# A change to a kernel

A Trainium2 kernel in raw Bass. Each change is traced through the code before it is run; then its result is given, and at the end why.

## The inputs

The reference program's inputs, by name, type and shape:

~~~text
L0_attn_x: float32 [8, 1024, 256]
L0_attn_Mq: float32 [256, 512]
L0_attn_Mk: float32 [256, 512]
L0_attn_Mv: float32 [256, 256]
L0_ffn_w_gate: float32 [704, 256]
L0_ffn_w_up: float32 [704, 256]
L0_ffn_w_down: float32 [256, 704]
L1_attn_w_qkv: float32 [256, 768]
L1_attn_b_qkv: float32 [768]
L1_attn_g_q: float32 [16]
L1_attn_be_q: float32 [16]
L1_attn_g_k: float32 [16]
L1_attn_be_k: float32 [16]
L1_attn_w_proj: float32 [256, 256]
L1_attn_b_proj: float32 [256]
L1_ffn_W: float32 [256, 256]
L1_ffn_b: float32 [256]
L1_ffn_R: float32 [8, 256]
L1_ffn_A: float32 [8, 16, 256]
L1_ffn_B: float32 [8, 256, 16]
~~~

## The kernel

This version passes the check below. Parts that the changes do not touch are left out, as marked.

~~~python
from contextlib import ExitStack
import numpy as np
import concourse.bass as bass
from concourse import mybir
F32 = mybir.dt.float32
F16 = mybir.dt.float16
BF16 = mybir.dt.bfloat16
I32 = mybir.dt.int32
U32 = mybir.dt.uint32
ALU = mybir.AluOpType
ACT = mybir.ActivationFunctionType
AXX = mybir.AxisListType.X
NB = 8
NT = 8
D = 256
FI = 704
FH = FI // 2
EPS = 1e-5
EXPMASK = 0x7F800000
# ... lines 20 to 25 stand in the diff
    def __init__(self, nc, ctx):
        self.nc, self.ctx = nc, ctx
        self.engines = ("pe", "act", "dve", "pool", "sp")
        self.lanes = {s: {e: [] for e in self.engines} for s in ("load", "a", "b")}
# ... lines 30 to 38 left out
    def op(self, engine, stage, waits, call, *args, cost=None, **more):
        token = self.token_of(f"{engine}_{stage}", 1)
        if cost is None:
            n = max(int(np.prod(v.shape[1:])) for v in (*args, *more.values()) if isinstance(v, bass.AP))
            cost = 0.06 + n * {"act": 0.83, "dve": 1.04, "pool": 2.2}[engine] / 1000
        self.lanes[self.lane][engine].append(
            ([t for t in waits if t is not None], call, args, more, token, 1, cost, DELAY[engine]))
        return token
    def dma(self, stage, waits, transfers, engine="sp"):
        waits = [t for t in waits if t is not None]
        for pair in transfers:
            token = self.token_of(f"dma_{stage}", 16)
            self.lanes[self.lane][engine].append((waits, self.nc.sync.dma_start, pair, {}, token, 16, 0.05, 2.5))
            waits = []
# ... lines 53 to 59 left out
    def merge(self):
        now = dict.fromkeys(self.engines, 0.0)
        ends = {(name, 0): 0.0 for name in self.sems}
        at = {(s, e): 0 for s in self.lanes for e in self.engines}
# ... lines 64 to 72 left out
        def ready(s, e, item):
# ... lines 74 to 115 left out
        assert all(head(s, e) is None for s, e in at)
        self.model = now
    def replay(self, engine, handle):
        todo, at = self.todo[engine], 0
        seen, register = {}, None
        while at < len(todo):
# ... lines 122 to 146 left out
            at = stop + 1
    def run(self, handle, item, seen):
        waits, call, args, more, (name, _), step = item[:6]
        for token in waits:
# ... lines 151 to 154 left out
def build(nc, a, out):
    with ExitStack() as ctx:
        q = Queue(nc, ctx)
        V, S, P, T = nc.vector, nc.scalar, nc.gpsimd, nc.tensor
# ... lines 159 to 173 stand in the diff
        gb = sb("gb", [128, 4])
        half = sb("half", [128, 1])
        halfp = sb("halfp", [1, 2])
        iota = sb("iota", [128, 8])
        fl = sb("fl", [128, 16])
        flag = sb("flag", [1, 1], I32)
        x = [sb(f"x{i}", [128, NT, D]) for i in range(2)]
        def region(name, size):
            big = sb(name, [128, size], mybir.dt.uint8)
            def view(at, shape, dt=F32):
                n = int(np.prod(shape)) * (4 if dt == F32 else 2)
                assert at + n <= size
                v = big[:, at:at + n].bitcast(dt)
# ... lines 187 to 190 left out
        K = 1024
        ua = region("ua", 52 * K)
        sh = ua(36 * K, [16, 512], F16).rearrange("p (w l j) n -> p w l j n", w=2, l=2)
        qa = ua(0, [8, 512], F16)
        qb = ua(8 * K, [8, 512], F16)
        ka = ua(16 * K, [8, 512], F16)
        vv = ua(24 * K, [8, 256])
        vs = [ua((32 + i) * K, [8, 32]) for i in range(4)]
# ... lines 199 to 206 stand in the diff
        hilo = [ub((12 + 4 * i) * K, [2048], F16).rearrange("p (w l g n) -> p w l g n", w=2, l=2, g=2) for i in range(2)]
# ... lines 208 to 214 stand in the diff
        zz = sb("zz", [128, 8])
        rz = sb("rz", [128, 8])
        st, ag, var, rstd, am, sc, rs = ({s_: sb(f"{n}{s_}", sh_) for s_ in "ab"} for n, sh_ in (
            ("st", [128, NT, 6]), ("ag", [128, NT, 2]), ("var", [128, NT]), ("rstd", [128, NT]),
            ("am", [128, 64]), ("sc", [128, 64]), ("rs", [128, 64])))
        small = sb("small", [128, 512])
        nm16 = sb("nm16", [64, 2, 128], F16)
        idx = sb("idx", [128, NT, 8], U32)
        pa = ctx.enter_context(nc.psum_tensor("pa", [128, 2048], F32))
        pva = ctx.enter_context(nc.psum_tensor("pva", [128, 512], F32))
        pb = ctx.enter_context(nc.psum_tensor("pb", [128, 1024], F32))
        pvb = ctx.enter_context(nc.psum_tensor("pvb", [128, 512], F32))
        scr = nc.dram_tensor("scr", [2, 2, 2, 256, 1024], F16, kind="Internal").ap()
        class Ring:
            def __init__(self, areas):
                self.areas, self.free, self.at = areas, [None] * len(areas), -1
            def take(self):
                self.at = (self.at + 1) % len(self.areas)
                return self.at, self.areas[self.at], self.free[self.at]
        rings = {"a": Ring([pva[:, :], *(pa[:, 512 * i:512 * i + 512] for i in range(4))]),
                 "b": Ring([pvb[:, :], pb[:, 0:512], pb[:, 512:1024]])}
        def r2(w):
            return w.rearrange("(k p) n -> p k n", p=128)
        def rows(v):
            return v.rearrange("(a n) -> a n", a=1).to_broadcast([128, v.shape[0]])
        def mm(stage, waits, dst, w, m, start=True, stop=True, trans=False, shared=False):
            n = int(np.prod(m.shape[1:]))
            cost = n * (4 if w.dtype == F32 and not trans else 1) / (4 if w.shape[1] <= 32 else 1) / 2400 + 0.03
            more = {"is_transpose": True} if trans else {}
# ... lines 244 to 256 stand in the diff
        def load_x(b, waits):
            xin[b % 2] = q.dma(f"x{b % 2}", waits, [(x[b % 2][:, :, :], tiles_of(b))])
# ... lines 259 to 266 stand in the diff
        for c, name in enumerate(("g_q", "be_q", "g_k", "be_k")):
            for h in range(8):
                ld.append((
                    gb[16 * h:16 * h + 16, c:c + 1], a["L1_attn_" + name].rearrange("(n a) -> n a", a=1)))
        for e in range(8):
            ld.append((small[16 * e:16 * e + 16, 0:256], a["L1_ffn_A"][e]))
        ld.append((small[0:8, 256:512], a["L1_ffn_R"]))
        weights_in = q.dma("weights", [], ld)
        m0 = q.op("pool", "const", [], P.memset, ident[:, :], 0.0)
        ident_in = q.op("pool", "const", [m0], P.affine_select,
            out=ident[:, :], in_=ident[:, :], compare_op=ALU.not_equal, fill=1.0, base=0,
            pattern=[[-1, 128]], channel_multiplier=1)
        half_in = q.op("pool", "const", [], P.memset, half[:, :], -0.5)
        q.op("pool", "const", [], P.memset, halfp[:, :], 0.5)
        for e in range(8):
# ... lines 282 to 292 stand in the diff
            am_, sc_, rs_ = am[s_], sc[s_], rs[s_]
            def blk(v):
                return v.rearrange("p (b s) -> p b s", s=16)
            def wide(v):
                return v[0:rn, 0:nb].unsqueeze(2).to_broadcast([rn, nb, 16])
            k1 = q.op("dve", "quant_" + s_, [*waits, *tmp_free], V.tensor_reduce,
                am_[0:rn, 0:nb], blk(src), AXX, ALU.max, apply_absolute_value=True)
            k2 = q.op("dve", "quant_" + s_, [k1], V.tensor_scalar,
                sc_[0:rn, 0:nb], am_[0:rn, 0:nb], 1.0 / 6.0, 1e-12, ALU.mult, ALU.max)
            k3 = q.op("dve", "quant_" + s_, [k2], V.reciprocal, rs_[0:rn, 0:nb], sc_[0:rn, 0:nb])
            k4 = q.op("dve", "quant_" + s_, [k3], V.tensor_scalar,
                rs_[0:rn, 0:nb], rs_[0:rn, 0:nb], NUDGE, None, ALU.mult)
            k5 = q.op("dve", "quant_" + s_, [k4], V.tensor_tensor, blk(t0), blk(src), wide(rs_), ALU.mult)
            k6 = q.op("dve", "quant_" + s_, [k5], V.tensor_scalar,
                t1.bitcast(I32), t0.bitcast(I32), EXPMASK, None, ALU.bitwise_and)
            k7 = q.op("dve", "quant_" + s_, [k6], V.tensor_scalar, t1, t1, 1.0, MAGIC, ALU.max, ALU.mult)
            k8 = q.op("dve", "quant_" + s_, [k7], V.tensor_tensor, t2, t0, t1, ALU.add)
            k9 = q.op("dve", "quant_" + s_, [k8], V.tensor_tensor, t0, t2, t1, ALU.subtract)
            eng = V if last == "dve" else P
            return q.op(last, "quantised_" + s_, [k9], eng.tensor_tensor, blk(dst), blk(t0), wide(sc_), ALU.mult)
        def prep():
            ring = rings["b"]
# ... lines 315 to 326 stand in the diff
                    row[0:rn, 0:cols], src[n0:n0 + rn, :])])
                d = quant("b", row[0:rn, 0:cols], out_[0:rn, 0:cols], cols,
                                     (t0[0:rn, 0:cols], t1[0:rn, 0:cols], row[0:rn, 0:cols]),
                                     [t_in], [free_mid[n % 2]], rn=rn)
                free_in[n % 2] = d
                for c0 in range(0, cols, 128):
# ... lines 333 to 339 stand in the diff
                row = tq[4 * (n0 // 128)]
                t_in = q.dma(f"wrow{n0 // 128}", [free_in[n0 // 128]], [(
                    row[:, 0:256], a["L1_ffn_W"][n0:n0 + 128, :])])
# ... lines 343 to 356 stand in the diff
                for o in range(2) for e in range(8)])
# ... lines 358 to 374 stand in the diff
            p4, w1 = small[0:1, 0:64], small[0:1, 64:128]
            b0 = q.dma("gbrow", [t], [(
                p4[:, 16 * c:16 * c + 16], a["L1_attn_" + name].rearrange("(a n) -> a n", a=1))
                for c, name in enumerate(("g_q", "be_q", "g_k", "be_k"))])
            b1 = None
            for n, (c, d_) in enumerate(((0, 2), (0, 3), (1, 2), (1, 3))):
                b1 = q.op("dve", "bound1", [b0], V.tensor_tensor,
                    w1[:, 16 * n:16 * n + 16], p4[:, 16 * c:16 * c + 16], p4[:, 16 * d_:16 * d_ + 16], ALU.mult)
            b2 = q.op("dve", "bound1", [b1], V.tensor_reduce, fl[0:1, 8:9], w1[:, 0:16], AXX, ALU.max, apply_absolute_value=True)
            b3 = q.op("dve", "bound1", [b1], V.tensor_reduce, fl[0:1, 9:10], w1[:, 48:64], AXX, ALU.add, apply_absolute_value=True)
            b4 = q.op("dve", "bound1", [b1], V.tensor_tensor, w1[:, 16:48], w1[:, 16:48], w1[:, 16:48], ALU.mult)
            b5 = q.op("dve", "bound1", [b4], V.tensor_reduce,
                fl[0:1, 10:12], w1[:, 16:48].rearrange("p (a b) -> p a b", a=2), AXX, ALU.add)
            b6 = q.op("pool", "bound1", [b5], P.tensor_tensor, fl[0:1, 10:12], fl[0:1, 10:12], halfp[0:1, 0:2], ALU.pow)
            b7 = q.op("dve", "bound1", [b6], V.tensor_reduce, fl[0:1, 12:13], fl[0:1, 10:12], AXX, ALU.add)
# ... lines 390 to 395 left out
            F["b"]["region"] = [t, ring.free[i], d]
        ready = {}
        ln_b = [None]
        F = {s_: {"xh": [], "xT": [], "region": [], "oT": [], "nmax": [None] * 32} for s_ in "ab"}
        F["a"]["x"] = x_of_a
        def layernorm(s_, xb, xh, waits):
            for t in range(NT):
                s1 = q.op("dve", "ln_" + s_, waits[t], V.bn_stats, st[s_][:, t, :], xb[:, t, :])
                s2 = q.op("dve", "ln_" + s_, [s1], V.bn_aggr, ag[s_][:, t, :], st[s_][:, t, :])
            s3 = q.op("pool", "ln_" + s_, [s2, half_in], P.tensor_scalar,
                var[s_][:, :], ag[s_][:, :, 1], EPS, None, ALU.add)
            s4 = q.op("pool", "ln_" + s_, [s3], P.tensor_tensor,
                rstd[s_][:, :], var[s_][:, :], half[:, 0:1].to_broadcast([128, NT]), ALU.pow)
            toks = []
            for t in range(NT):
# ... lines 411 to 417 stand in the diff
                ar = area.rearrange("p (k t c) -> p k t c", k=2, t=2)
                for t in range(2):
# ... lines 420 to 430 stand in the diff
            last_x = [None] * NT
            vt = []
            for tp in range(4):
# ... lines 434 to 444 stand in the diff
            nmax_free = F["a"]["nmax"]
            def project(hf):
                for jp in range(4):
# ... lines 448 to 460 stand in the diff
            def fill(hf, parts_in, waits):
                fns = []
                for par in range(2):
                    for dst, r0, w, l in ((qa, 0, 0, 0), (qa, 64, 0, 0), (ka, 0, 1, 0), (ka, 64, 1, 1), (qb, 0, 0, 1), (qb, 64, 0, 1)):
                        fns.append((
                            dst[r0:r0 + 64, par::2, :], sh[64 * par:64 * par + 64, w, l, :, :]))
                tk = q.dma(f"fill0_{hf}", [parts_in, *waits], fns)
                sh_free[0] = tk
                return tk
            def scores(g, c, area, waits):
                o = 128 * (g % 4)
                for w_, qq in ((0, qa), (1, qb)):
                    for jh in range(2):
                        tk = mm("s0", waits, area[:, 512 * jh:512 * jh + 512], ka[:, c, o:o + 128],
# ... lines 475 to 498 left out
            def finish(g, tk):
                oT = oTs["a"]
# ... lines 501 to 548 left out
            F["a"]["region"] = [lastp, s_last]
            F["a"]["xh"] = [lastp]
            return last_x
        def ffn0(b, xb, last_x):
            ring, xT = rings["a"], xTs["a"]
            toks = layernorm("a", xb, xha, [[t] for t in last_x])
            reg = F["a"]["region"]
            dq = []
            for hf in range(2):
                xf = xha[:, 4 * hf:4 * hf + 4, :].rearrange("p t d -> p (t d)")
                dq.append(quant("a", xf, xf, 1024, tqa, [toks[4 * hf + 3], *reg]))
# ... lines 560 to 566 stand in the diff
            def gate_up(t):
                h = hh[t % 2]
                up = []
                for hv in range(2):
                    areas = []
# ... lines 572 to 622 stand in the diff
            out_ = down(NT - 1, hq)
            add(NT - 1, *out_)
            tk = out_[0]
            F["a"]["xh"] = F["a"]["region"] = [tk]
            return res
        def heads(b, xb, last_x):
            ring, xT = rings["b"], xTs["b"]
            toks = layernorm("b", xb, xhb, [[t] for t in last_x])
            ln_b[0] = toks[-1]
            reg = F["b"]["region"]
            xt = to_T("b", xhb, toks)
            tr_free, f_free, hl_free = [None, None], [None, None], [None, None]
            v_in = None
            def columns(n):
                return small[:, 64 * n:64 * n + 64]
            def norm(tp):
                nonlocal v_in
                qk, sq, _ = tqn[tp % 2]
                for t in range(2):
# ... lines 642 to 658 stand in the diff
                h = q.op("act", "hsq", [b1], S.activation, sq, qk, ACT.Square)
                h = q.op("dve", "hn", [h], V.tensor_reduce, v, sg, AXX, ALU.add)
                h = q.op("dve", "hn", [h], V.tensor_scalar, v, v, 1.0 / 16, EPS, ALU.mult, ALU.add)
                h = q.op("dve", "hn", [h], V.tensor_scalar, y.bitcast(I32), v.bitcast(I32), -0.5, float(0x5F3759DF),
                         ALU.mult, ALU.add)
                for _ in range(3):
                    h = q.op("dve", "hn", [h], V.tensor_tensor, w, y, y, ALU.mult)
                    h = q.op("dve", "hn", [h], V.scalar_tensor_tensor, w, w, -0.5, v, ALU.mult, ALU.mult)
                    h = q.op("dve", "hn", [h], V.scalar_tensor_tensor, y, w, 1.5, y, ALU.add, ALU.mult)
# ... lines 668 to 670 left out
            def spill(tp, h):
                qk, _, fq = tqn[tp % 2]
                qg = qk.rearrange("p (g d) -> p g d", d=16)
                h = q.op("dve", "hn", [h], V.tensor_tensor, qg, qg, wide(columns(4 * (tp % 2) + 2)), ALU.mult)
                hl = hilo[tp % 2]
                for w_ in range(2):
                    i, area, free = ring.take()
                    ar = area.rearrange("p (g t c) -> p g t c", g=2, t=2)
# ... lines 679 to 683 left out
                    k1 = ring.free[i] = q.op("act", "affine", [tr_free[tp % 2], f_free[tp % 2], ready["gb"]], S.activation,
                                             f, area, ACT.Identity, scale=gb[:, 2 * w_:2 * w_ + 1],
                                             bias=gb[:, 2 * w_ + 1:2 * w_ + 2])
# ... lines 687 to 695 left out
            for tp in range(4):
                nxt = norm(tp + 1) if tp < 3 else None
                k3 = spill(tp, h)
                h = nxt
            F["b"]["region"] = [k3, *tr_free, *hl_free]
            return [*hl_free, k3], v_in
        def attn1(b, xb, spills, v_in):
            ring, xT = rings["b"], xTs["b"]
            reg = F["b"]["region"]
            attn = xhb
            pvb_free, slots = [ring.free[0]], [[ring.free[1]], [ring.free[2]]]
            QS, KS = (0, 0, 1, 1), (0, 1, 0, 1)
            e_free = [reg] * 10
            last_s = []
            n_e = n_s = 0
            at_tok = [None] * NT
            oT_free = [None, None]
# ... lines 713 to 719 stand in the diff
                            dst[16 * s_:16 * s_ + 16, :, :],
                            scr[b % 2, w_, sl[s_], 128 * gi:128 * gi + 128, :].rearrange("(h d) n -> d h n", d=16)))
                qk_in = q.dma(f"fill1_{gi}", [*spills, *last_s, *reg, const_in], lqk)
                before = [*slots[0], *slots[1], *pvb_free]
                q.branch(flag[0:1, 0:1], ready["flag"], ("pe", "act", "dve", "sp"))
                pf = before
                for h in range(8):
                    for qc in range(8):
                        for kh in range(2):
                            tk = mm("sm", [qk_in, kop_ones, *pf], pb[:, 512 * kh:512 * kh + 512],
# ... lines 730 to 732 left out
                t1 = transpose("mT", pf, pb[0:64, 0:128], nmax["b"][:, :])
                n1 = q.op("act", "mhi", [t1], S.copy, nm16[:, 0, :], pb[0:64, 0:128])
                n2 = q.op("dve", "mlo", [n1], V.tensor_tensor, nm16[:, 1, :], pb[0:64, 0:128], nm16[:, 0, :], ALU.subtract)
# ... lines 736 to 748 left out
                def finish(hg, qh, tk):
                    nonlocal pvb_free
                    oT = oTs["b"][:, 512 * qh:512 * qh + 512]
# ... lines 752 to 754 left out
                    ar = pvb[:, :].rearrange("p (t h d) -> p t h d", t=4, h=4)
# ... lines 756 to 770 left out
                for hg in (2 * gi, 2 * gi + 1):
                    for qh, c in ((qh, c) for qh in range(2) for c in range(8)):
                        te, es = [], []
                        for hl in range(4):
# ... lines 775 to 780 left out
                            tk = mm("s1", [mrow, qk_in, *slots[e_ % 2]], pt,
                                    kop[0:66, h, 128 * c:128 * c + 128], qop[0:66, h, 512 * qh:512 * qh + 512])
                            tz = q.op("act", "e1", [tk, *e_free[e_]], S.activation, EB[e_], pt, ACT.Exp)
                            slots[e_ % 2] = [tz]
                            te.append(tz)
                            es.append(e_)
                        prev = (hg, qh, c, es, te)
                last_s = [tk]
                tk = run_pv(*prev)
# ... lines 790 to 806 stand in the diff
        def moe(xb, last_x):
            ring, xT = rings["b"], xTs["b"]
            toks = layernorm("b", xb, xhb, [[t] for t in last_x])
            xt = to_T("b", xhb, toks)
            p_in = q.op("pool", "xb2", [toks[-1]], P.tensor_tensor,
                xb[:, :, :], xb[:, :, :], bmoe[:, :].unsqueeze(1).to_broadcast([128, 8, 256]), ALU.add)
            def part(n):
                return small[:, 64 * n:64 * n + 64].rearrange("p (t e) -> p t e", t=8)
            lg, l8, ex, e8, gt, w2 = (part(n) for n in range(6))
            s8, d8, r8 = small[:, 384:392], small[:, 392:400], small[:, 400:408]
            hb = oTs["b"][:, :].rearrange("p (t n) -> p t n", t=8)
            w_in = ready["all"]
# ... lines 819 to 828 stand in the diff
            g3 = q.op("dve", "gate", [g2], V.tensor_reduce, s8, ex, AXX, ALU.add)
            for t in range(NT):
                m8 = q.op("dve", "gate", [g2], V.max, e8[:, t, :], ex[:, t, :])
                mi = q.op("dve", "gate", [m8], V.max_index, idx[:, t, :], e8[:, t, :], ex[:, t, :])
            it = iota[:, :].unsqueeze(1).to_broadcast([128, 8, 8])
            g4 = q.op("dve", "gate", [mi, const_in], V.tensor_tensor, w2, it, idx[:, :, 0:1].to_broadcast([128, 8, 8]), ALU.is_equal)
            g5 = q.op("dve", "gate", [mi], V.tensor_tensor, gt, it, idx[:, :, 1:2].to_broadcast([128, 8, 8]), ALU.is_equal)
            g6 = q.op("dve", "gate", [g4, g5], V.tensor_tensor, gt, gt, w2, ALU.add)
            g7 = q.op("dve", "gate", [g6], V.tensor_tensor, gt, gt, ex, ALU.mult)
            g8 = q.op("dve", "gate", [g7], V.tensor_reduce, d8, gt, AXX, ALU.add)
            g9 = q.op("dve", "gate", [g8, g3], V.scalar_tensor_tensor, d8, s8, 1e-6, d8, ALU.mult, ALU.add)
            g10 = q.op("dve", "gate", [g9], V.reciprocal, r8, d8)
            g11 = q.op("dve", "gate", [g10], V.tensor_tensor, gt, gt, r8.unsqueeze(2).to_broadcast([128, 8, 8]), ALU.mult)
# ... lines 842 to 865 stand in the diff
        x_out = [None, None]
        mid = [None, None]
        def first(b):
            xb = x[b % 2]
            toks = layernorm("a", xha, xha, [[F["a"]["x"]]] * NT)
            xt = to_T("a", xha, toks)
            r = attn0(b, xb, xt)
            mid[b % 2] = ffn0(b, xb, r)
        def second(b):
            xb = x[b % 2]
            spills, v_in = heads(b, xb, mid[b % 2])
            r = attn1(b, xb, spills, v_in)
            r = moe(xb, r)
            x_out[b % 2] = q.dma(f"out{b % 2}", [r[-1]], [(
                out[b].rearrange("(t p) d -> p t d", p=128), xb[:, :, :])])
# ... lines 881 to 931 left out
~~~

## The check

Each version is built for the chip and then run in the instruction-level simulator with its race detector on. The run must end, and the outputs must be finite and agree with the reference within bounds. A version can fail by a data race, a semaphore race, a deadlock, NaN or inf, wrong values, a read of memory that it has not written, or a refusal by the build. The simulator fills memory that was never written with NaN and refuses most reads of bytes that still belong to an earlier tile.

## Change 1, to the kernel above

~~~diff
--- before.py
+++ after.py
@@ -20,6 +20,7 @@
 MAGIC = 1.5 * 2.0 ** 22
 NUDGE = 1.0 - 2.0 ** -23
 SAFE = 60.0
+WS, AS, HS = 64.0, 16.0, 64.0
 DELAY = {"pe": 0.07, "act": 0.2, "dve": 0.12, "pool": 0.15}
 BONUS = {"load": 100.0, "a": 0.0, "b": 3.5}
 class Queue:
@@ -159,15 +160,15 @@
         def sb(name, shape, dt=F32):
             return ctx.enter_context(nc.sbuf_tensor(name, shape, dt))
         ident = sb("ident", [128, 128])
-        mq = sb("mq", [128, 2, 512])
-        mk = sb("mk", [128, 2, 512])
-        mv = sb("mv", [128, 2, 256])
-        wgu = sb("wgu", [128, 2, 2, FI])
-        wd = sb("wd", [128, 6, 256])
-        wqkv = sb("wqkv", [128, 2, 768])
-        wproj = sb("wproj", [128, 2, 256])
-        wmoe = sb("wmoe", [128, 2, 392])
-        bt = sb("bt", [128, 256])
+        mq = sb("mq", [128, 2, 2, 512], F16)
+        mk = sb("mk", [128, 2, 2, 512], F16)
+        mv = sb("mv", [128, 2, 2, 256], F16)
+        wgu = sb("wgu", [128, 2, 2, 2, FI], F16)
+        wd = sb("wd", [128, 2, 6, 256], F16)
+        wqkv = sb("wqkv", [128, 2, 2, 768], F16)
+        wproj = sb("wproj", [128, 2, 2, 256], F16)
+        wmoe = sb("wmoe", [128, 2, 2, 392], F16)
+        bt = sb("bt", [128, 2, 256], F16)
         bqkv = sb("bqkv", [128, 768])
         bproj = sb("bproj", [128, 256])
         bmoe = sb("bmoe", [128, 256])
@@ -199,8 +200,8 @@
         EA = [ua((36 + 4 * i) * K, [1024]) for i in range(4)]
         xha = ua(36 * K, [8, 256])
         tqa = [ua((24 + 4 * i) * K, [1024]) for i in range(3)]
-        hh = [ua(2816 * i, [FI]) for i in range(7)]
-        hT = ua(20 * K, [6, 128])
+        hh = [ua(3072 * i, [768]) for i in range(2)] + [ua(6144 + 2816 * i, [FI]) for i in range(5)]
+        hT = ua(20 * K, [12, 128], F16).rearrange("p (l k) c -> p l k c", l=2)
         ub = region("ub", 52 * K)
         EB = [ub(2 * K * i, [512]) for i in range(10)]
         tqn = [[ub(at * K + 4 * K * i, [1024]) for i in range(3)] for at in (0, 20)]
@@ -208,7 +209,11 @@
         qop = ub(20 * K, [8, 1024], F16)
         kop = ub(36 * K, [8, 1024], F16)
         xhb = sb("xhb", [128, NT, D])
-        xTs = {s_: sb(f"xT{s_}", [128, 2, 1024]) for s_ in "ab"}
+        raw = {"mq": ub(24 * K, [2, 512]), "mk": ub(28 * K, [2, 512]), "mv": ub(32 * K, [2, 256])}
+        xhb_flat = xhb[:, :, :].rearrange("p t d -> p (t d)")
+        raw["qkv"] = xhb_flat[:, 0:1536].rearrange("p (k n) -> p k n", k=2)
+        raw["proj"] = xhb_flat[:, 1536:2048].rearrange("p (k n) -> p k n", k=2)
+        xTs = {s_: sb(f"xT{s_}", [128, 2, 2, 1024], F16) for s_ in "ab"}
         vaug = sb("vaug", [128, NT, 16, 17])
         oTs = {"a": sb("oTa", [128, 256]), "b": sb("oTb", [128, 1024])}
         nmax = {"a": sb("nmaxa", [128, 32]), "b": sb("nmaxb", [128, 64])}
@@ -244,13 +249,20 @@
             if shared:
                 more["skip_group_check"] = True
             return q.op("pe", stage, waits, T.matmul, dst, w, m, start=start, stop=stop, cost=cost, **more)
+        def mm3(stage, waits, dst, w, m, start=True, stop=True):
+            mm(stage, waits, dst, w[0], m[0], start=start, stop=False)
+            mm(stage, [], dst, w[0], m[1], start=False, stop=False)
+            return mm(stage, [], dst, w[1], m[0], start=False, stop=stop)
+        def split(stage, waits, hi, lo, src, scale):
+            c = q.op("act", stage, waits, S.activation, hi, src, ACT.Copy, scale=scale)
+            return q.op("dve", stage, [c], V.scalar_tensor_tensor, lo, src, scale, hi, ALU.mult, ALU.subtract)
         def transpose(stage, waits, dst, src):
             n = src.shape[0]
             return mm(stage, waits, dst, src, ident[0:n, 0:n], trans=True)
         a_in = q.dma("attn0_weights", [], [
-            (mq[:, :, :], r2(a["L0_attn_Mq"])),
-            (mk[:, :, :], r2(a["L0_attn_Mk"])),
-            (mv[:, :, :], r2(a["L0_attn_Mv"]))])
+            (raw["mq"], r2(a["L0_attn_Mq"])),
+            (raw["mk"], r2(a["L0_attn_Mk"])),
+            (raw["mv"], r2(a["L0_attn_Mv"]))])
         xin = [None, None]
         def tiles_of(b):
             return a["L0_attn_x"][b].rearrange("(t p) d -> p t d", p=128)
@@ -259,8 +271,8 @@
         x_of_a = q.dma("xha", [], [(xha, tiles_of(0))])
         load_x(0, [])
         ld = []
-        ld.append((wqkv[:, :, :], r2(a["L1_attn_w_qkv"])))
-        ld.append((wproj[:, :, :], r2(a["L1_attn_w_proj"])))
+        ld.append((raw["qkv"], r2(a["L1_attn_w_qkv"])))
+        ld.append((raw["proj"], r2(a["L1_attn_w_proj"])))
         ld.append((bqkv[:, :], rows(a["L1_attn_b_qkv"])))
         ld.append((bproj[:, :], rows(a["L1_attn_b_proj"])))
         ld.append((bmoe[:, :], rows(a["L1_ffn_b"])))
@@ -282,11 +294,13 @@
             q.op("pool", "const", [], P.memset, iota[:, e:e + 1], float(e))
         q.op("pool", "const", [], P.memset, vaug[:, :, :, 16:17], 1.0)
         kop_ones = q.op("dve", "prep", [], V.memset, kop[64:66, :, :], 1.0)
-        const_in = q.op("pool", "const", [], P.memset, wd[:, 5, :], 0.0)
+        const_in = q.op("pool", "const", [], P.memset, wd[:, :, 5, :], 0.0)
         pv_zero = q.op("dve", "prep", [], V.memset, pvb[:, :], 0.0)
         rings["b"].free[0] = pv_zero
-        mq_in = q.op("dve", "prep", [a_in], V.tensor_scalar,
-            mq[:, :, :], mq[:, :, :], 0.125, None, ALU.mult)
+        mv_in = split("wmv", [a_in], mv[:, 0, :, :], mv[:, 1, :, :], raw["mv"], WS)
+        split("wmq", [a_in], mq[:, 0, :, :], mq[:, 1, :, :], raw["mq"], WS / 8)
+        mk_in = split("wmk", [a_in], mk[:, 0, :, :], mk[:, 1, :, :], raw["mk"], WS)
+        proj_in = split("wproj", [weights_in], wproj[:, 0, :, :], wproj[:, 1, :, :], raw["proj"], WS)
         def quant(s_, src, dst, n, tmp, waits, tmp_free=(), last="dve", rn=128):
             nb = n // 16
             t0, t1, t2 = tmp
@@ -315,12 +329,14 @@
             tq = [ub(2816 * i, [FI]) for i in range(8)]
             free_in, free_mid = [None, None], [None, None]
             jobs = []
+            def wsplit(waits, dst, src):
+                return split("wsplit", waits, dst[:, 0, :], dst[:, 1, :], src, WS)
             for s_, name in enumerate(("L0_ffn_w_gate", "L0_ffn_w_up")):
                 for n0 in range(0, FI, 128):
                     rn = min(128, FI - n0)
-                    jobs.append((a[name], n0, rn, 256, lambda k, w, s_=s_, n0=n0, rn=rn: wgu[:, k, s_, n0:n0 + rn]))
+                    jobs.append((a[name], n0, rn, 256, lambda k, w, s_=s_, n0=n0, rn=rn: wgu[:, :, k, s_, n0:n0 + rn]))
             for n0 in (0, 128):
-                jobs.append((a["L0_ffn_w_down"], n0, 128, FI, lambda k, w, n0=n0: wd[0:w, k, n0:n0 + 128]))
+                jobs.append((a["L0_ffn_w_down"], n0, 128, FI, lambda k, w, n0=n0: wd[0:w, :, k, n0:n0 + 128]))
             for n, (src, n0, rn, cols, put) in enumerate(jobs):
                 row, out_, t0, t1 = (tq[4 * (n % 2) + i] for i in range(4))
                 t_in = q.dma(f"wrow{n % 2}", [free_in[n % 2]], [(
@@ -333,7 +349,7 @@
                     w = min(128, cols - c0)
                     i, area, free = ring.take()
                     t = transpose("wtr", [d, free, ident_in], area[0:w, 0:rn], out_[0:rn, c0:c0 + w])
-                    ring.free[i] = q.op("act", "wcopy", [t, const_in], S.copy, put(c0 // 128, w), area[0:w, 0:rn])
+                    ring.free[i] = wsplit([t, const_in], put(c0 // 128, w), area[0:w, 0:rn])
                     free_mid[n % 2] = t
             ready["ffn"] = ring.free[i]
             for n0 in (0, 128):
@@ -343,14 +359,14 @@
                 for k in range(2):
                     i, area, free = ring.take()
                     t = transpose("wtr", [t_in, free], area[:, 0:128], row[:, k * 128:k * 128 + 128])
-                    ring.free[i] = q.op("act", "wcopy", [t], S.copy, wmoe[:, k, n0:n0 + 128], area[:, 0:128])
+                    ring.free[i] = wsplit([t], wmoe[:, :, k, n0:n0 + 128], area[:, 0:128])
                 free_in[n0 // 128] = t
             for k in range(2):
                 i, area, free = ring.take()
                 transpose("wtr", [weights_in, free], area[:, 0:128], small[:, k * 128:k * 128 + 128])
                 t = transpose("wtr", [weights_in], area[:, 128:136], small[0:8, 256 + k * 128:384 + k * 128])
-                q.op("act", "wcopy", [t], S.copy, wmoe[:, k, 264:392], area[:, 0:128])
-                ring.free[i] = q.op("act", "wcopy", [t], S.copy, wmoe[:, k, 256:264], area[:, 128:136])
+                wsplit([t], wmoe[:, :, k, 264:392], area[:, 0:128])
+                ring.free[i] = wsplit([t], wmoe[:, :, k, 256:264], area[:, 128:136])
             row = tq[0]
             t_in = q.dma("wrow0", [free_in[0]], [(
                 row[:, 256 * o + 16 * e:256 * o + 16 * e + 16], a["L1_ffn_B"][e, o * 128:(o + 1) * 128, :])
@@ -358,17 +374,19 @@
             for o in range(2):
                 i, area, free = ring.take()
                 t = transpose("wtr", [t_in, free], area[:, 0:128], row[:, 256 * o:256 * o + 128])
-                ring.free[i] = q.op("act", "wcopy", [t], S.copy, bt[:, o * 128:(o + 1) * 128], area[:, 0:128])
-            wv = wqkv[:, :, 0:512].rearrange("p k (g d) -> p k g d", d=16)
+                ring.free[i] = wsplit([t], bt[:, :, o * 128:(o + 1) * 128], area[:, 0:128])
+            wv = raw["qkv"][:, :, 0:512].rearrange("p k (g d) -> p k g d", d=16)
             bv = bqkv[:, 0:512].rearrange("p (g d) -> p g d", d=16)
             c0 = q.op("dve", "centre", [weights_in, t], V.tensor_reduce,
                       small[:, 256:320].rearrange("p (k g) -> p k g", k=2), wv, AXX, ALU.add)
             c0 = q.op("dve", "centre", [weights_in, t], V.tensor_reduce, small[:, 320:352], bv, AXX, ALU.add)
             c1 = q.op("dve", "centre", [c0], V.tensor_scalar, small[:, 256:352], small[:, 256:352], -1.0 / 16, None, ALU.mult)
-            q.op("dve", "centre", [c1], V.tensor_tensor, wv, wv,
+            c2 = q.op("dve", "centre", [c1], V.tensor_tensor, wv, wv,
                  small[:, 256:320].rearrange("p (k g) -> p k g", k=2).unsqueeze(3).to_broadcast([128, 2, 32, 16]), ALU.add)
-            ready["qkv"] = q.op("dve", "centre", [c1], V.tensor_tensor, bv, bv,
+            ready["bias"] = q.op("dve", "centre", [c1], V.tensor_tensor, bv, bv,
                                 small[:, 320:352].unsqueeze(2).to_broadcast([128, 32, 16]), ALU.add)
+            ready["qkv"] = split("wqkv", [c2], wqkv[:, 0, :, :], wqkv[:, 1, :, :], raw["qkv"], WS)
+            F["b"]["xh"] = [ready["qkv"], proj_in]
             ready["gb"] = q.op("dve", "prep", [weights_in], V.tensor_scalar,
                 gb[:, 0:2], gb[:, 0:2], 0.25, None, ALU.mult)
             ready["all"] = ring.free[i]
@@ -411,7 +429,7 @@
                 toks.append(q.op("dve", "lnout_" + s_, [s4, *F[s_]["xh"]], V.tensor_scalar,
                     xh[:, t, :], xb[:, t, :], ag[s_][:, t, 0:1], rstd[s_][:, t:t + 1], ALU.subtract, ALU.mult))
             return toks
-        def to_T(s_, src, toks):
+        def to_T(s_, src, toks, scale=1.0):
             got, ring, xT = [], rings[s_], xTs[s_]
             for tp in range(4):
                 i, area, free = ring.take()
@@ -420,11 +438,17 @@
                     for k in range(2):
                         tk = transpose("tT_" + s_, [toks[2 * tp + t], free, ident_in], ar[:, k, t, :],
                                        src[:, 2 * tp + t, k * 128:(k + 1) * 128])
-                got.append(q.op("act", "xT_" + s_, [tk, *F[s_]["xT"]], S.copy,
-                    xT[:, :, 256 * tp:256 * tp + 256].rearrange("p k (t c) -> p k t c", t=2), ar))
+                hi, lo = (xT[:, l, :, 256 * tp:256 * tp + 256].rearrange("p k (t c) -> p k t c", t=2) for l in range(2))
+                got.append(split("xT_" + s_, [tk, *F[s_]["xT"]], hi, lo, ar, scale))
                 ring.free[i] = got[-1]
             F[s_]["xh"] = [tk]
             return got
+        def columns_of(xT, k, t):
+            return parts(xT, k, slice(128 * t, 128 * t + 128))
+        def add_to(stage, waits, dst, area, scale):
+            return q.op("dve", stage, waits, V.scalar_tensor_tensor, dst, area, scale, dst, ALU.mult, ALU.add)
+        def parts(v, k, *at):
+            return [v[(slice(None), l, k, *at)] for l in range(2)]
         def attn0(b, xb, xt):
             ring, xT = rings["a"], xTs["a"]
             reg = F["a"]["region"]
@@ -434,11 +458,11 @@
                 i, area, free = ring.take()
                 for t in range(2):
                     for k in range(2):
-                        tk = mm("v0", [xt[tp], free, a_in], area[:, 256 * t:256 * t + 256],
-                                xT[:, k, 128 * (2 * tp + t):128 * (2 * tp + t) + 128], mv[:, k, :],
+                        tk = mm3("v0", [xt[tp], free, mv_in], area[:, 256 * t:256 * t + 256],
+                                 columns_of(xT, k, 2 * tp + t), parts(mv, k, slice(0, 256)),
                                 start=(k == 0), stop=(k == 1))
-                ring.free[i] = q.op("act", "v0", [tk, *reg], S.copy,
-                    vv[:, 2 * tp:2 * tp + 2, :], area.rearrange("p (t n) -> p t n", t=2))
+                ring.free[i] = q.op("act", "v0", [tk, *reg], S.activation,
+                    vv[:, 2 * tp:2 * tp + 2, :], area.rearrange("p (t n) -> p t n", t=2), ACT.Copy, scale=1 / WS)
                 vt.append(ring.free[i])
             pva_free = [None]
             sh_free = [None]
@@ -448,13 +472,12 @@
                     for w, wt in ((0, mq), (1, mk)):
                         i, area, free = ring.take()
                         for k in range(2):
-                            tk = mm("qk0", [xt[2 * hf], xt[2 * hf + 1], free, mq_in, a_in], area,
-                                    wt[:, k, 128 * jp:128 * jp + 128], xT[:, k, 512 * hf:512 * hf + 512],
+                            tk = mm3("qk0", [xt[2 * hf], xt[2 * hf + 1], free, mk_in], area,
+                                     parts(wt, k, slice(128 * jp, 128 * jp + 128)),
+                                     parts(xT, k, slice(512 * hf, 512 * hf + 512)),
                                     start=(k == 0), stop=(k == 1))
-                        c = q.op("act", "hi0", [tk, sh_free[0], *reg], S.copy, sh[:, w, 0, jp, :], area)
-                        c2 = q.op("dve", "lo0", [c], V.tensor_tensor,
-                            sh[:, w, 1, jp, :], area, sh[:, w, 0, jp, :], ALU.subtract)
-                        ring.free[i] = c2
+                        c2 = ring.free[i] = split("qk0", [tk, sh_free[0], *reg], sh[:, w, 0, jp, :], sh[:, w, 1, jp, :],
+                                                  area, 1 / WS)
                 if hf == 1:
                     F["a"]["xT"] = [tk]
                 return c2
@@ -560,7 +583,8 @@
             xt = to_T("a", xha, [dq[0]] * 4 + [dq[1]] * 4)
             if b + 1 < NB:
                 F["a"]["x"] = q.dma("xha", [*F["a"]["xh"], *dq], [(xha, tiles_of(b + 1))])
-            zero = q.op("pool", "hzero", reg, P.memset, hT[:, 5, :], 0.0)
+            for h in hh[0:2]:
+                zero = q.op("pool", "hzero", reg, P.memset, h[:, FI:768], 0.0)
             th_free, h_free, hT_free, q_free = [None, None], [None, None], None, None
             res = []
             w_in = ready["ffn"]
@@ -572,51 +596,45 @@
                     for s_ in range(2):
                         i, area, free = ring.take()
                         for k in range(2):
-                            tk = mm("gu", [xt[t // 2], free, w_in], area[:, 0:FH], xT[:, k, 128 * t:128 * t + 128],
-                                    wgu[:, k, s_, FH * hv:FH * hv + FH], start=(k == 0), stop=(k == 1))
+                            tk = mm3("gu", [xt[t // 2], free, w_in], area[:, 0:FH], columns_of(xT, k, t),
+                                     parts(wgu, k, s_, slice(FH * hv, FH * hv + FH)), start=(k == 0), stop=(k == 1))
                         areas.append((i, area, tk))
                     (ig, ga, mg), (iu, au, mu) = areas
                     th = hh[2 + hv]
                     t1 = q.op("act", "tanh", [mg, th_free[hv], *reg], S.activation,
-                        th[:, 0:FH], ga[:, 0:FH], ACT.Tanh, scale=0.5)
+                        th[:, 0:FH], ga[:, 0:FH], ACT.Tanh, scale=0.5 / WS)
                     t2 = q.op("dve", "silu", [t1], V.scalar_tensor_tensor,
                         th[:, FH:2 * FH], th[:, 0:FH], 1.0, ga[:, 0:FH], ALU.add, ALU.mult)
                     ring.free[ig] = t2
                     th_free[hv] = q.op("dve", "h", [t2, mu, h_free[t % 2]], V.scalar_tensor_tensor,
-                        h[:, FH * hv:FH * hv + FH], th[:, FH:2 * FH], 0.5, au[:, 0:FH], ALU.mult, ALU.mult)
+                        h[:, FH * hv:FH * hv + FH], th[:, FH:2 * FH], 0.5 / WS ** 2, au[:, 0:FH], ALU.mult, ALU.mult)
                     ring.free[iu] = th_free[hv]
                     up.append(th_free[hv])
                 return up
             def down(t, hq):
                 nonlocal hT_free
                 h = hh[t % 2]
-                for half_ in range(2):
+                for k0, k1 in ((0, 4), (4, 6)):
                     i, area, free = ring.take()
-                    for k in (range(4) if half_ == 0 else range(4, 6)):
-                        w = 128 if k < 5 else 64
-                        tk = transpose("hT", [hq, free], area[0:w, 128 * (k % 4):128 * (k % 4) + 128], h[:, 128 * k:128 * k + w])
-                    if half_ == 0:
-                        cp = q.op("act", "hT", [tk, hT_free, zero], S.copy,
-                            hT[:, 0:4, :], area.rearrange("p (k c) -> p k c", k=4))
-                    else:
-                        q.op("act", "hT", [tk], S.copy, hT[:, 4, :], area[:, 0:128])
-                        cp = q.op("act", "hT", [tk], S.copy, hT[0:64, 5, :], area[0:64, 128:256])
-                    ring.free[i] = cp
+                    for k in range(k0, k1):
+                        tk = transpose("hT", [hq, free, zero], area[:, 128 * (k - k0):128 * (k - k0) + 128], h[:, 128 * k:128 * k + 128])
+                    ar = area[:, 0:128 * (k1 - k0)].rearrange("p (k c) -> p k c", c=128)
+                    cp = ring.free[i] = split("hT", [tk, hT_free], hT[:, 0, k0:k1, :], hT[:, 1, k0:k1, :], ar, HS)
                 h_free[t % 2] = tk
                 i, area, free = ring.take()
                 for k in range(6):
-                    tk = mm("down", [cp, free], area[:, 0:256], hT[:, k, :], wd[:, k, :], start=(k == 0), stop=(k == 5))
+                    tk = mm3("down", [cp, free], area[:, 0:256], parts(hT, k, slice(0, 128)), parts(wd, k, slice(0, 256)), start=(k == 0), stop=(k == 5))
                 hT_free = tk
                 return tk, i, area
             def add(t, tk, i, area):
-                res.append(q.op("dve", "x2", [tk], V.tensor_tensor, xb[:, t, :], xb[:, t, :], area[:, 0:256], ALU.add))
+                res.append(add_to("x2", [tk], xb[:, t, :], area[:, 0:256], 1 / (WS * HS)))
                 ring.free[i] = res[-1]
             hq = None
             for t in range(NT):
                 up = gate_up(t)
                 if t:
                     out_ = down(t - 1, hq)
-                hq = quant("a", hh[t % 2], hh[t % 2], FI, hh[4:7], up, last="dve")
+                hq = quant("a", hh[t % 2][:, 0:FI], hh[t % 2][:, 0:FI], FI, hh[4:7], up, last="dve")
                 if t:
                     add(t - 1, *out_)
             F["a"]["xT"] = [up[-1]]
@@ -642,17 +660,15 @@
                     tt = 2 * tp + t
                     i, area, free = ring.take()
                     for k in range(2):
-                        m1 = mm("qkv", [xt[tp], free, ready["qkv"]], area, xT[:, k, 128 * tt:128 * tt + 128],
-                                wqkv[:, k, 0:512], start=(k == 0), stop=(k == 1))
-                    b1 = ring.free[i] = q.op("dve", "bias", [m1, tr_free[tp % 2], *reg], V.tensor_tensor,
-                                             qk[:, 512 * t:512 * t + 512], area, bqkv[:, 0:512], ALU.add)
+                        m1 = mm3("qkv", [xt[tp], free, ready["qkv"]], area, columns_of(xT, k, tt), parts(wqkv, k, slice(0, 512)), start=(k == 0), stop=(k == 1))
+                    b1 = ring.free[i] = q.op("dve", "bias", [m1, tr_free[tp % 2], ready["bias"], *reg], V.scalar_tensor_tensor,
+                                             qk[:, 512 * t:512 * t + 512], area, 1 / WS, bqkv[:, 0:512], ALU.mult, ALU.add)
                     i2, area2, free2 = ring.take()
                     for k in range(2):
-                        m2 = mm("qkv", [free2], area2[:, 0:256], xT[:, k, 128 * tt:128 * tt + 128],
-                                wqkv[:, k, 512:768], start=(k == 0), stop=(k == 1))
-                    v_in = ring.free[i2] = q.op("dve", "bias", [m2, const_in, *reg], V.tensor_tensor,
-                                                vaug[:, tt, :, 0:16], area2[:, 0:256].rearrange("p (h d) -> p h d", d=16),
-                                                bqkv[:, 512:768].rearrange("p (h d) -> p h d", d=16), ALU.add)
+                        m2 = mm3("qkv", [free2], area2[:, 0:256], columns_of(xT, k, tt), parts(wqkv, k, slice(512, 768)), start=(k == 0), stop=(k == 1))
+                    v_in = ring.free[i2] = q.op("dve", "bias", [m2, const_in, *reg], V.scalar_tensor_tensor,
+                                                vaug[:, tt, :, 0:16], area2[:, 0:256].rearrange("p (h d) -> p h d", d=16), 1 / WS,
+                                                bqkv[:, 512:768].rearrange("p (h d) -> p h d", d=16), ALU.mult, ALU.add)
                 F["b"]["xT"] = [m2]
                 sg = sq.rearrange("p (g d) -> p g d", d=16)
                 v, y, w = (columns(4 * (tp % 2) + n) for n in range(1, 4))
@@ -713,7 +729,7 @@
             for gi in range(2):
                 lqk = [(
                     qop[64 + c:65 + c, :, :].rearrange("a h (c n) -> a (h c) n", n=128),
-                    wd[64:128, 5, 0:64].bitcast(F16)) for c in range(2)]
+                    wd[64:128, 0, 5, 0:128]) for c in range(2)]
                 for s_ in range(4):
                     for w_, dst, sl in ((0, qop, QS), (1, kop, KS)):
                         lqk.append((
@@ -790,17 +806,16 @@
             F["b"]["oT"] = [*oT_free]
             ring.free = [pvb_free[0], slots[0][0], slots[1][0]]
             F["b"]["region"] = [tk, *last_s]
-            xt = to_T("b", attn, at_tok)
+            xt = to_T("b", attn, at_tok, AS)
             p_in = q.op("pool", "xb1", [mid[b % 2][-1], ln_b[0]], P.tensor_tensor,
                 xb[:, :, :], xb[:, :, :], bproj[:, :].unsqueeze(1).to_broadcast([128, 8, 256]), ALU.add)
             res = []
             for t in range(NT):
                 i, area, free = ring.take()
                 for k in range(2):
-                    tk = mm("proj", [xt[t // 2], free], area[:, 0:256], xT[:, k, 128 * t:128 * t + 128], wproj[:, k, :],
-                            start=(k == 0), stop=(k == 1))
-                res.append(q.op("dve", "x3", [tk, p_in], V.tensor_tensor,
-                    xb[:, t, :], xb[:, t, :], area[:, 0:256], ALU.add))
+                    tk = mm3("proj", [xt[t // 2], free, proj_in], area[:, 0:256], columns_of(xT, k, t),
+                             parts(wproj, k, slice(0, 256)), start=(k == 0), stop=(k == 1))
+                res.append(add_to("x3", [tk, p_in], xb[:, t, :], area[:, 0:256], 1 / (WS * AS)))
                 ring.free[i] = res[-1]
             F["b"]["xT"] = [tk]
             return res
@@ -819,10 +834,9 @@
             for t in range(NT):
                 i, area, free = ring.take()
                 for k in range(2):
-                    tk = mm("rt", [xt[t // 2], free, w_in], area[:, 0:136], xT[:, k, 128 * t:128 * t + 128],
-                            wmoe[:, k, 256:392], start=(k == 0), stop=(k == 1))
-                c0 = q.op("dve", "lg", [tk], V.tensor_copy, lg[:, t, :], area[:, 0:8])
-                c1 = ring.free[i] = q.op("act", "hb", [tk, c0, *F["b"]["oT"]], S.copy, hb[:, t, :], area[:, 8:136])
+                    tk = mm3("rt", [xt[t // 2], free, w_in], area[:, 0:136], columns_of(xT, k, t), parts(wmoe, k, slice(256, 392)), start=(k == 0), stop=(k == 1))
+                c0 = q.op("dve", "lg", [tk], V.tensor_scalar, lg[:, t, :], area[:, 0:8], 1 / WS, None, ALU.mult)
+                c1 = ring.free[i] = q.op("act", "hb", [tk, c0, *F["b"]["oT"]], S.activation, hb[:, t, :], area[:, 8:136], ACT.Copy, scale=1 / WS)
                 mx = q.op("dve", "lg", [c0], V.max, l8[:, t, :], lg[:, t, :])
             g1 = q.op("dve", "gate", [mx], V.tensor_tensor, ex, lg, l8[:, :, 0:1].to_broadcast([128, 8, 8]), ALU.subtract)
             g2 = q.op("act", "gate", [g1], S.activation, ex, ex, ACT.Exp)
@@ -842,24 +856,24 @@
             hg_ = oTs["b"][:, :].rearrange("p (g r) -> p g r", r=16)
             g12 = q.op("dve", "gh", [g11, c1], V.tensor_tensor,
                 hg_, hg_, small[:, 256:320].unsqueeze(2).to_broadcast([128, 64, 16]), ALU.mult)
-            ght = tqn[0][0]
+            ght = ub(0, [2, 1024], F16)
             cps = []
             for hf in range(2):
                 i, area, free = ring.take()
                 for t in range(4):
                     t1 = transpose("ghT", [g12, free], area[:, 128 * t:128 * t + 128], hb[:, 4 * hf + t, :])
-                cps.append(q.op("act", "ghT", [t1, *F["b"]["region"]], S.copy, ght[:, 512 * hf:512 * hf + 512], area))
+                cps.append(split("ghT", [t1, *F["b"]["region"]], ght[:, 0, 512 * hf:512 * hf + 512], ght[:, 1, 512 * hf:512 * hf + 512], area, 1.0))
                 ring.free[i] = cps[-1]
             F["b"]["oT"] = [t1]
             res = []
             for t in range(NT):
                 i, area, free = ring.take()
                 for k in range(2):
-                    mm("base", [free], area[:, 0:256], xT[:, k, 128 * t:128 * t + 128], wmoe[:, k, 0:256],
-                       start=(k == 0), stop=False)
-                tk = mm("base", [cps[t // 4]], area[:, 0:256], ght[:, 128 * t:128 * t + 128], bt[:, :], start=False, stop=True)
-                res.append(q.op("dve", "x4", [tk, p_in], V.tensor_tensor,
-                    xb[:, t, :], xb[:, t, :], area[:, 0:256], ALU.add))
+                    mm3("base", [free], area[:, 0:256], columns_of(xT, k, t), parts(wmoe, k, slice(0, 256)),
+                        start=(k == 0), stop=False)
+                tk = mm3("base", [cps[t // 4]], area[:, 0:256], [ght[:, l, 128 * t:128 * t + 128] for l in range(2)],
+                         [bt[:, l, :] for l in range(2)], start=False, stop=True)
+                res.append(add_to("x4", [tk, p_in], xb[:, t, :], area[:, 0:256], 1 / WS))
                 ring.free[i] = res[-1]
             F["b"]["xT"] = F["b"]["region"] = [tk]
             return res
~~~

### Trace

1. The hunks in order.
 - Constants WS=64, AS=16, HS=64.
 - Weight tensors become fp16 with an extra hi/lo axis.
 - `hh` and `hT` are re-laid in `ua`; `raw` views are added in `ub` and `xhb`; `xTs` becomes fp16 hi/lo.
 - `mm3` and `split` are added; the attention weights load into `raw`.
 - The `wd` memset is widened and four weight splits are added.
 - `prep` uses `wsplit`; centring acts on `raw["qkv"]`; `F["b"]["xh"]` is seeded.
 - `to_T` splits with a scale; `columns_of`, `add_to` and `parts` are added.
 - attn0, ffn0, heads, attn1 and moe use `mm3` and rescale; `ght` becomes fp16.

2. Space. `mq` was 2·512·4 = 4096 bytes and is now 2·2·512·2 = 4096. The same identity holds for the other weights and for `xTs`. No new `sb` tensor appears, so there is no growth.

3. `ua` layout. `hh[0:2]` takes 0 to 6144. `hh[2:7]` ends at 6144+5·2816 = 20224. `hT` starts at 20480 and takes 12·128·2 = 3072, ending at 23552. `tqa` starts at 24576. No overlap.

4. Are the `raw` views in `ub` hit by `prep`? `tq` ends at 8·2816 = 22528. `raw["mq"]` is 24K to 28K, `mk` 28K to 32K, `mv` 32K to 34K. `kop` starts at 36K, so `kop_ones` misses them too. The first overlapping writer is `tqn[1]` (20K to 32K) in `heads`. That waits, through `xt` and `layernorm`, on `mid[0]`. `mid[0]` depends on `qk0`, which waits `mk_in`. The DVE split of mq stands before that of mk in the same lane, and the Trainium skill's page "VectorE: DVE Perf Modes" gives the held-start model while the architecture pages name that queue strict FIFO. The ACT half of mq is waited on by its DVE half. Closed by `free, mk_in]`.

5. Is `xhb` overwritten before the qkv and proj weights are consumed? 1536+512 = 2048 floats fill it exactly. `lnout_b` waits `*F["b"]["xh"]`, which `prep` sets to `[ready["qkv"], proj_in]`. Both are DVE tokens issued after the matching ACT half. Centring writes `wv` at `c2`, and the split waits `[c2]`. The bias half has its own token, waited by `ready["bias"]` in `norm`. The call of `prep` is left out, but `second` needs its `ready` entries, so it must be traced earlier.

6. Is the split legal and ordered? ACT writes `hi = scale·src`; DVE then waits `c` and writes `src·scale − hi`. DVE has at most one PSUM input, and outputs go to SBUF, so fp16 is allowed. Its SBUF input starts at partition 0. The returned DVE token covers both readers of the bank. The DVE half does not list the buffer-free wait, but `c` did, so it follows transitively.

7. `mm3`. For k=0 the first matmul carries start=True and the next two start=False. For k=1 all have start=False and only the last has stop. Products are hi·hi, hi·lo and lo·hi; the missing lo·lo is near 2^-22. In `base` the group is 2·3+3 = 9 matmuls, with one start and one stop. In v0, t=1 starts after t=0's group ended in the same bank, so the cleared bits cost nothing.

8. Scales.
 - mq: WS/8, divided by WS, gives 0.125.
 - tanh: 0.5/WS on ga·64. silu keeps a factor 64, au another 64, and 0.5/WS² removes both.
 - down: 1/(WS·HS). proj: 1/(WS·AS).
 - Router and hb: 1/WS. base: xT·WS and ght·bt·WS, then 1/WS.
 - qkv: 1/WS, then the bias.
 All agree. fp16 range would need |h| above 1023 to overflow.

9. Padding. The transposes now read `h[:, 640:768]`. Columns 704 to 767 are written by the two pool memsets; `zero` is the later token of one semaphore, so it counts both, and the transposes wait `[hq, free, zero]`. `quant` touches only `0:FI`. The memsets wait `reg`. For (4,6), `ar` is area columns 0 to 255, all written. `wd[:, :, 5, :]` is zeroed for both halves; `wsplit` fills partitions 0 to 63 after `const_in`. The DMA source `wd[64:128, 0, 5, 0:128]` is 64·128 fp16 zeros, matching a row of 8·1024.

10. `xT` reuse. `hi` waits `F[s_]["xT"]`; `F` is the last PE token of the previous reader, or in `ffn0` `up[-1]`, a DVE token that waits on the last gate/up matmul through `mu`. `parts(wgu, k, s_, slice)` gives `[:, l, k, s_, slice]`, matching the five axes. `hT` and `ght` are indexed l first, as written.

11. Does any new DVE read meet another engine in one PSUM bank? In `to_T`, `hT`, `qk0` and `ghT`, ACT then DVE is ordered by `c`. The router orders `hb` behind `c0`. In `prep` there is one exception: `wsplit([t], wmoe[:, :, k, 264:392], area[:, 0:128])` followed by `wsplit([t], wmoe[:, :, k, 256:264], area[:, 128:136])`. The second ACT read waits only on `t`, so it can run while DVE reads columns 0 to 127 of the same bank. The previous code used ACT for both. The Trainium skill's page "PSUM — Partial Sum Buffer" says two engines colliding on one bank and quadrant raise an error, reads against reads included. This is a real hazard on the chip.

12. Would the check report it? Both accesses are reads, of disjoint columns, and neither changes bytes. A detector working on conflicting accesses sees no write. The printed lines do not show whether its bank rule covers two reads. The values stay right: the next PE write waits on the last DVE token, which follows the first DVE half and both ACT halves. So this stays possible, not certain.

13. Semaphores. New names such as `act_wmv`, `dve_wsplit` and `dve_hT` each belong to one engine, so no semaphore gains a second incrementer. The total count sits in left-out lines, and so does `token_of`. No new wait points backward, so no cycle arises.

14. Weighing. Layout, ordering, scales and first writes close. The riskiest reuse is raw weights inside `xhb`, closed by `F["b"]["xh"] = [ready["qkv"], proj_in]`. The one open fault is the read-read bank overlap of step 11, which would be a B if the detector counts it. The forecast is a pass, with that reserve.

Verdict before the run: it passes the check (chance of passing: 64 in 100).

### Result

The version failed with a data race.

~~~text
PsumBankConflict: PSUM bank conflict (core 0): DVE READ(pb) and the earlier Activation READ(pb) both use PSUM bank 5, partitions 0-31, and nothing orders them: the earlier instruction is Activation instruction #102 and engine DVE is only synchronized with Activation instructions through #101.
Prior Instruction I-26329 : ACT Activation out=[dt.float16@wmoe_set+256:[[1568, 128], [1, 8]]] in=[dt.float32@pb_set+128:[[1024, 128], [1, 8]], 0, 64, 0] func=ActivationFunctionType.Copy  update:S[act_wsplit]++1
Current Instruction I-35113 : DVE TensorScalarPtr wait:S[act_wsplit]>=41 out=[dt.float16@wmoe_set+1048:[[1568, 128], [1, 128]]] in=[dt.float32@pb_set:[[1024, 128], [1, 128]], 64, dt.float16@wmoe_set+264:[[1568, 128], [1, 128]]] op0=AluOpType.mult reverse0=False op1=AluOpType.subtract reverse1=False apply_transpose=False is_tensor_scalar_addr=False is_scalar_tensor_tensor=True is_tensor_tensor_scan=False negate_second_output=False  update:S[dve_wsplit]++1
~~~

## Trying a fix

Step 11 found this. DVE waits for `act_wsplit` at 41, after 24 gate and up, 12 down and 4 `W` increments; that is the 264:392 half. The conflicting read, Activation #102 from `pb_set+128`, is the 42nd and waits only on `t`. It must wait for the first split's DVE token.

~~~diff
--- before.py
+++ after.py
@@ -366,6 +366,6 @@
                 transpose("wtr", [weights_in, free], area[:, 0:128], small[:, k * 128:k * 128 + 128])
                 t = transpose("wtr", [weights_in], area[:, 128:136], small[0:8, 256 + k * 128:384 + k * 128])
-                wsplit([t], wmoe[:, :, k, 264:392], area[:, 0:128])
-                ring.free[i] = wsplit([t], wmoe[:, :, k, 256:264], area[:, 128:136])
+                first_half = wsplit([t], wmoe[:, :, k, 264:392], area[:, 0:128])
+                ring.free[i] = wsplit([first_half], wmoe[:, :, k, 256:264], area[:, 128:136])
             row = tq[0]
             t_in = q.dma("wrow0", [free_in[0]], [(
~~~

The chain becomes ACT, DVE, ACT, DVE on the one bank, for both values of `k`, and the first ACT still waits on `t`. The other printed splits take one bank once, and the router already orders `hb` behind `c0`. No semaphore, space or backward wait is added. What remains is a fault that the early stop hid, such as fp16 accuracy or a reuse in left-out lines; a pass is the likelier outcome. Chance of passing: 80 in 100.

The patched version passed the check.

The run confirms that no conflict remains in the check; the patched version was not run on a chip. The patch cures the fault for both values of `k`, giving up the overlap of the first DVE read with the second ACT read. The cause's "must wait for the first split's DVE token" is too strong: a DVE half that waited for both ACT reads would also order the pair. No printed line elsewhere needs mending.

## Why change 1 failed

The deciding rule is in the Trainium skill's page "PSUM — Partial Sum Buffer": two engines must not use one bank and quadrant at once, reads against reads and disjoint columns included. Before the change both copies were ACT `S.copy`, so one engine read the bank. On a chip an overlap raises `PSUM_COLLISION`, and colliding reads mostly return wrong data. Whether these short reads would overlap in time was not run.

The trace in hindsight. Step 11 found the pair and the rule. Step 12 went wrong: "A detector working on conflicting accesses sees no write" assumed a byte-based detector, although the page cited in step 11 counts reads against reads. "So this stays possible, not certain" also fails: no wait orders the first split's DVE read against the second split's ACT read, so step 14 should have forecast a data race.

Step 12's "The values stay right" does not hold for a chip, where the same page has colliding readers mostly get wrong data.

The patched version passed with only the two `wsplit` lines changed, so no other reuse that the trace weighed failed the check.

To carry over. When a PSUM read by one engine becomes a read by ACT followed by one by DVE, list every other access to the same bank and quadrant. Require that any two on different engines be ordered, by a wait or a chain of waits, reads and disjoint columns included.
